# A change to a kernel

A Trainium2 kernel in raw Bass. Each change is traced through the code before it is run; then its result is given, and at the end why.

## The inputs

The reference program's inputs, by name, type and shape:

~~~text
L0_attn_x: float32 [4, 512, 512]
L0_attn_Wq: float32 [512, 2048]
L0_attn_Wk: float32 [512, 2048]
L0_attn_Wv: float32 [512, 2048]
L0_attn_Wa: float32 [512, 2048]
L0_attn_ba: float32 [2048]
L0_attn_Wb: float32 [512, 16]
L0_attn_bb: float32 [16]
L0_attn_Wg: float32 [512, 2048]
L0_attn_Wo: float32 [2048, 512]
L0_attn_cqw: float32 [2048, 1, 4]
L0_attn_cqb: float32 [2048]
L0_attn_ckw: float32 [2048, 1, 4]
L0_attn_ckb: float32 [2048]
L0_attn_cvw: float32 [2048, 1, 4]
L0_attn_cvb: float32 [2048]
L0_attn_ln_w: float32 [128]
L0_attn_ln_b: float32 [128]
L0_ffn_W_up: float32 [2048, 512]
L0_ffn_W_gate: float32 [2048, 512]
L0_ffn_W_down: float32 [512, 2048]
~~~

## The kernel

This version passes the check below. Parts that the changes do not touch are left out, as marked.

~~~python
import numpy as np
import concourse.bass as bass
from concourse import mybir
from contextlib import ExitStack
F32 = mybir.dt.float32
F32R = mybir.dt.float32r
ALU = mybir.AluOpType
ACT = mybir.ActivationFunctionType
AX = mybir.AxisListType
P = 128
B, S, HID = 4, 512, 512
NH, DV, KW = 16, 128, 4
E = 2048
HB = NH * B
CH = 32
NCH = S // CH
BL = 8
NBL = CH // BL
PAIRS = BL * (BL - 1) // 2
# ... lines 20 to 34 left out
    def sem(self, name):
        return self.ctx.enter_context(self.nc.semaphore(f"{self.phase}_{name}"))
# ... lines 37 to 41 left out
def projections(nc, x, w_mats, ba, wb, bb, conv_w, conv_b, scr):
    with ExitStack() as ctx:
# ... lines 44 to 55 left out
        outs = {n: m.sb(f"o_{n}", [P, NCH, B, CH]) for n in ("q", "k", "ng", "vt", "A", "g")}
# ... lines 57 to 65 left out
        s_x = [m.sem(f"x{i}") for i in range(4)]
# ... lines 67 to 78 left out
        s_y = m.sem("y")
# ... lines 80 to 86 left out
        s_ng = m.sem("ng")
# ... lines 88 to 90 left out
        s_st = {n: m.sem(f"st_{n}") for n in ("q", "k", "ng", "vt", "A", "g", "r")}
# ... lines 92 to 104 left out
        def _(sp):
            for i in range(NT):
                if i >= 4:
                    sp.wait_ge(s_xt, i - 3)
                sp.dma_start(x_in[:, i % 4, :, :], x_rows[i, :, :].rearrange("p (k d) -> p k d", k=KT)).then_inc(s_x[i % 4], 16)
# ... lines 110 to 130 left out
            def head(h, first, left):
                if not first:
                    sp.wait_ge(s_st["ng"], 16 * h)
                sp.dma_start(outs["ng"][:, :, :, :].rearrange("p c b t -> p (c b t)"),
# ... lines 135 to 138 left out
                store("ng")
# ... lines 140 to 163 left out
        def _(pool):
# ... lines 165 to 175 left out
            def head(h, first):
                n = [0]
                def step(ins):
# ... lines 179 to 181 left out
                def mul(out, in0, in1, after=None):
                    if after:
                        pool.wait_ge(s_pr, N_PR * h + after)
                    return step(nc.gpsimd.tensor_tensor(out, in0, in1, ALU.mult))
# ... lines 186 to 191 left out
                step(nc.gpsimd.memset(to(tI, mid), 1.0))
                step(nc.gpsimd.tensor_copy(to(tI, mid - 1), at(av, mid - 1)))
# ... lines 194 to 196 left out
                step(nc.gpsimd.tensor_copy(to(tI, 5), at(ra, 4)))
# ... lines 198 to 200 left out
                step(nc.gpsimd.tensor_copy(to(tA, 2), at(ra, 3)))
                k = mul(to(tA, 0), to(tA, 1), at(ra, 1), k)
                step(nc.gpsimd.tensor_copy(to(tA, 4), at(av, 4)))
# ... lines 204 to 213 left out
                step(nc.gpsimd.tensor_copy(rv[:, 1, :, :, 0:1], rv[:, 0, :, :, 0:1]))
# ... lines 215 to 219 left out
        def _(act):
# ... lines 221 to 236 left out
            def head(h, first, more):
# ... lines 238 to 242 left out
                def rows(mat):
# ... lines 244 to 247 left out
                    for b in range(B):
                        act.wait_ge(s_mm, TILES * h + PER_MAT * mat + b + 1)
                        nc.scalar.activation(y[YB[mat]][:, b, KW - 1:], bank[PER_MAT * mat + b][:, :], ACT.Copy).then_inc(s_y, 1)
# ... lines 251 to 286 left out
        def _(pe):
            pe.wait_ge(s_id, 2)
            for i in range(NT):
                pe.wait_ge(s_x[i % 4], 16 * (i // 4 + 1))
# ... lines 291 to 296 left out
            def product(out, mat, b):
                passes = [(w_hi, x_hi), (w_hi, x_lo), (w_lo, x_hi)]
                for k in range(KT):
                    for n, (w, xx) in enumerate(passes):
                        last = nc.tensor.matmul(out, w[:, mat, k, :], xx[:, k, b * S:(b + 1) * S],
# ... lines 302 to 307 left out
            def head(h, first):
                for mat in range(5):
                    pe.wait_ge(s_wlo, 5 * h + mat + 2)
                    for b in range(B):
                        j = PER_MAT * mat + b
                        before = j - 5
                        if before < 0 and j == 0:
                            if not first:
                                pe.wait_ge(s_y, 12 * h)
# ... lines 317 to 320 left out
                        else:
                            pe.wait_ge(s_y, 12 * h + before - PER_MAT + 1)
# ... lines 323 to 327 left out
        def _(dve):
# ... lines 329 to 344 left out
            def scaled_v(h):
                dve.wait_ge(s_silu, 3 * h + 1)
                dve.wait_ge(s_pr, N_PR * (h + 1))
                for b in range(B):
                    out = outs["vt"][:, :, b, :]
                    last = nc.vector.scalar_tensor_tensor(out=out, in0=tile(cv[CV[V]], b), scalar=float(DV) ** 0.5, in1=out,
                                                          op0=ALU.mult, op1=ALU.mult)
                last.then_inc(s_vt, 1)
            def head(h, first, more):
# ... lines 354 to 357 left out
                def taps_of(mat):
                    n = CV[mat]
                    dve.wait_ge(s_y, 12 * h + 4 * n + 4)
# ... lines 361 to 368 left out
                    nc.vector.tensor_scalar(out, yy[:, :, KW - 1:], tap(KW - 1), bias, ALU.mult, ALU.add).then_inc(s_tap, 1)
                    for k in range(KW - 1):
                        dve.wait_ge(s_tap, 12 * h + KW * n + k + 1)
                        nc.vector.scalar_tensor_tensor(out=out, in0=yy[:, :, k:k + S], scalar=tap(k), in1=out,
                                                       op0=ALU.mult, op1=ALU.add).then_inc(s_tap, 1)
                    split(mat)
                for b in range(B):
                    dve.wait_ge(s_mm, TILES * h + PER_MAT * A + b + 1)
                    nc.vector.tensor_scalar(av[:, b, :], bank[PER_MAT * A + b][:, :], ba_sb[:, bass.ds(h, 1)], Z_MIN,
                                            ALU.add, ALU.max).then_inc(s_z, 1)
                dve.wait_ge(s_exp, h + 1)
                nc.vector.tensor_scalar(ra[:, :, :], ra[:, :, :], 1.0, None, ALU.add).then_inc(s_ra, 1)
                dve.wait_ge(s_ra, h + 1)
                dve.wait_ge(s_bb, 16 * h + 16)
                for b in range(B):
                    out = outs["ng"][:, :, b, :]
                    last = nc.vector.scalar_tensor_tensor(out=out, in0=tile(ra, b), scalar=-1.0 / DV, in1=out,
                                                          op0=ALU.mult, op1=ALU.mult)
                last.then_inc(s_ng, 1)
                split(A)
                taps_of(V)
                taps_of(Q)
                scaled_v(h)
                taps_of(K)
                split(G)
            head(0, True, True)
            with dve.Fori(1, NH - 1) as h:
                head(h, False, True)
            head(NH - 1, False, False)
def recurrence(nc, scr):
    GR = HB // 4
    off = [sum(BL - 1 - i for i in range(j)) for j in range(BL)]
    HALF, QUART = HB // 2, HB // 4
    with ExitStack() as ctx:
        m = Mem(nc, ctx, "pb")
        kq = [m.sb(f"kq{i}", [P, 2, HB, CH]) for i in range(2)]
        ng = m.sb("ng", [P, HB, CH])
        rr = [m.sb(f"rr{i}", [P, 2, HB, NBL]) for i in range(2)]
        vt = m.sb("vt", [P, HB, CH])
        W = m.sb("W", [P, HB, CH])
        O = [m.sb(f"O{i}", [P, HB, CH]) for i in range(2)]
        X = m.sb("X", [P, HB, CH])
        XT = m.sb("XT", [P, GR, P])
        KTr = m.sb("KT", [P, GR, P])
        Gm = m.sb("Gm", [P, GR, 2, 4, CH])
        mask = m.sb("mask", [P, 2, 4, CH])
        crow = m.sb("crow", [P, HALF, P])
        UT = m.sb("UT", [P, HB, P])
        gst = m.sb("gst", [CH, 2, 512])
        gb = [m.sb(f"gb{i}", [P, HB, PAIRS]) for i in range(NBL)]
        tmp = m.sb("tmp", [P, HB, BL - 1])
        ident = m.sb("ident", [P, P])
        warm = m.sb("warm", [P, 512], mybir.dt.bfloat16)
        ps = [m.ps(f"ps{i}") for i in range(8)]
        psT, psD, wx = ps[0:2], ps[2:6], ps[6:8]
        w_of = [t[:, 0:HALF * BL].rearrange("p (h t) -> p h t", t=BL) for t in wx]
        x_of = [t[:, HALF * BL:2 * HALF * BL].rearrange("p (h t) -> p h t", t=BL) for t in wx]
        s_id = m.sem("id")
        s_mask = m.sem("mask")
        s_kq = [m.sem(f"kq{i}") for i in range(2)]
        s_ngl = m.sem("ngl")
        s_rl = [m.sem(f"rl{i}") for i in range(2)]
        s_vl = m.sem("vl")
        s_crl = m.sem("crl")
        s_cr = m.sem("cr")
        s_cw = m.sem("cw")
        s_xc = m.sem("xc")
        s_gw = [m.sem(f"gw{i}") for i in range(2)]
        s_gc = m.sem("gc")
        s_gb = [m.sem(f"gb{i}") for i in range(NBL)]
        s_tp = m.sem("tp")
        s_te = m.sem("te")
        s_dp = m.sem("dp")
        s_de = m.sem("de")
# ... lines 443 to 448 stand in the diff
        s_tk = m.sem("tk")
        s_wn = m.sem("wn")
        s_rs = m.sem("rs")
        s_us = m.sem("us")
        s_os = [m.sem(f"os{i}") for i in range(2)]
        T_START, T_CH = 12, 32
        T_GRAM = [4, 9, 12, 13]
        T_KT = [20, 21, 26, 27]
        T_XT, T_XT_LAST = [0, 5, 10, 14, 18, 22, 28, 30], [0, 4, 8, 10, 12, 14, 16, 18]
        t_xt = lambda n, hf, more: (T_XT if more else T_XT_LAST)[2 * n + hf]
        t_later = lambda hf, more: 2 + (5 if more else 4) * hf
        t_first = lambda hf: 16 + 8 * hf
        D_START, D_CH = 10, 32
        d_cross = lambda n, hf, more: 26 + hf if n == NBL - 1 and more else 2 * n + hf
# ... lines 463 to 475 stand in the diff
                sp.dma_start(flat(dst), flat(scr[name][c, :, :, :])).then_inc(sem, 16)
            def load_kq(c, p):
                load(kq[p][:, 0, :, :], "k", c, s_kq[p])
                load(kq[p][:, 1, :, :], "q", c, s_kq[p])
                for i in range(2):
                    sp.dma_start(flat(rr[p][:, i, :, :]), scr["r"][i, c, :, :, :, :].rearrange("p h b n -> p (h b n)")).then_inc(s_rl[p], 16)
            def load_crow(c, hf):
                sp.dma_start(flat(crow[:, :, :]), scr["crow"][c, HALF * hf:HALF * (hf + 1), :].rearrange("h v -> (h v)").partition_broadcast(P)).then_inc(s_crl, 16)
            def write_gram(c, at, j):
                sp.wait_ge(s_te, at + 1 + 4)
                sp.dma_start(scr["gram"][c, 0:CH * HB * CH].rearrange("(j x) -> j x", j=CH)[:, 512 * j:512 * j + 512],
                             gst[:, j % 2, :]).then_inc(s_gw[j % 2], 16)
            def compact(c):
                for k in range(2):
                    sp.wait_ge(s_gw[k], 32 * (c + 1))
                row = HB * CH
                with nc.allow_non_contiguous_dma(reason="compaction to the pairs, once per chunk"):
                    for j in range(BL - 1):
                        first = j * row + j + 1
                        src = scr["gram"][c, first:first + NBL * (BL * row + BL)].rearrange("(n s) -> n s", n=NBL)[:, 0:row]
                        sp.dma_start(scr["pairs"][c, :, :, off[j]:off[j + 1]],
                                     src.rearrange("n (h t) -> n h t", t=CH)[:, :, 0:BL - 1 - j]).then_inc(s_gc, 16)
            def load_gb(c, n):
                sp.dma_start(flat(gb[n][:, :, :]), scr["pairs"][c, n, :, :].rearrange("h k -> (h k)").partition_broadcast(P)).then_inc(s_gb[n], 16)
            def chunk(c, p, more, more2):
                at = T_START + T_CH * c
                if more:
                    write_gram(c + 1, at + T_GRAM[0], 0)
                    write_gram(c + 1, at + T_GRAM[1], 1)
                    sp.wait_ge(s_us, 8 * c + 4)
                    load_crow(c, 1)
                    write_gram(c + 1, at + T_GRAM[2], 2)
                    write_gram(c + 1, at + T_GRAM[3], 3)
                    compact(c + 1)
                    sp.wait_ge(s_wv, 2 * c + 2)
                    load(vt[:, :, :], "vt", c + 1, s_vl)
                    sp.wait_ge(s_gc, 16 * (BL - 1) * (c + 2))
# ... lines 513 to 531 stand in the diff
            load_kq(0, 0)
            sp.dma_start(all_decays, scr["r"][1, :, :, :, :, :].rearrange("c p h b n -> p c (h b n)")).then_inc(s_cr, 16)
            for j in range(4):
                write_gram(0, j, j)
            load(vt[:, :, :], "vt", 0, s_vl)
            compact(0)
            load(ng[:, :, :], "ng", 0, s_ngl)
            sp.wait_ge(s_gc, 16 * (BL - 1))
            for n in range(NBL):
                load_gb(0, n)
            sp.wait_ge(s_te, 8 + 4)
            sp.dma_start(scr["crow"].rearrange("c h v -> h c v"), decay_rows).then_inc(s_cw, 16)
            load_kq(1, 1)
            sp.wait_ge(s_cw, 16)
            load_crow(0, 0)
            with sp.Fori(0, NCH // 2 - 1) as i:
                for p in range(2):
                    chunk(i * 2 + p, p, True, True)
            chunk(NCH - 2, 0, True, False)
            chunk(NCH - 1, 1, False, False)
            for p in range(2):
                sp.wait_ge(s_os[p], 8 * NCH + 16 * p)
        def over_chunks(eng, chunk):
            with eng.Fori(0, NCH // 2 - 1) as i:
                for p in range(2):
                    chunk(i * 2 + p, i, p, True)
            chunk(NCH - 2, NCH // 2 - 1, 0, True)
            chunk(NCH - 1, NCH // 2 - 1, 1, False)
        @block.gpsimd
        def _(pool):
            tt = nc.gpsimd.tensor_tensor
            make_identity(nc, pool, ident, s_id)
# ... lines 564 to 570 stand in the diff
            nc.gpsimd.affine_select(out=mask[:, :, :, :], in_=mask[:, :, :, :], compare_op=ALU.is_ge, fill=0.0, base=0,
                                    pattern=[[0, 2], [-CH, 4], [0, CH]], channel_multiplier=1).then_inc(s_mask, 1)
            pool.wait_ge(s_mask, 2)
            nc.gpsimd.affine_select(out=mask[:, 0, :, :], in_=mask[:, 0, :, :], compare_op=ALU.is_ge, fill=0.0, base=0,
                                    pattern=[[CH, 4], [1, CH]], channel_multiplier=-1).then_inc(s_mask, 1)
            rows = mask[:, 1, :, :].rearrange("p i (n t) -> p i n t", t=BL)
            nc.gpsimd.affine_select(out=rows, in_=rows, compare_op=ALU.is_ge, fill=0.0, base=BL - 1,
                                    pattern=[[CH, 4], [BL, NBL], [0, BL]], channel_multiplier=-1).then_inc(s_mask, 1)
            def masked(made, w, hf):
                pool.wait_ge(s_te, made + 4)
                for a, steps in enumerate(window(w)):
                    gm = Gm[:, 8 * hf:8 * hf + 8, a, :, steps]
                    by = mask[:, a, :, steps].unsqueeze(1).broadcast_to([P, 8, 4, steps.stop - steps.start])
                    tt(gm, gm, by, ALU.mult).then_inc(s_gm, 1)
            def decay(e):
                uu = UT[:, 8 * e:8 * e + 8, :]
                tt(uu, uu, crow[:, 8 * (e % 4):8 * (e % 4) + 8, :], ALU.mult).then_inc(s_us, 1)
            def less_v(c, at, hf):
                pool.wait_ge(s_vl, 16 * c + 16)
# ... lines 590 to 596 stand in the diff
                    pool.wait_ge(s_crl, 32 * c + 16)
# ... lines 598 to 621 stand in the diff
            over_chunks(pool, chunk)
        @block.scalar
        def _(act):
            def copy_t(at, j, out):
# ... lines 626 to 632 stand in the diff
                    act.wait_ge(s_gw[j % 2], 16 * (2 * c + j // 2))
                act.wait_ge(s_tp, at + t + 1)
                nc.scalar.activation(gst[:, j % 2, :], psT[t % 2][0:CH, :], ACT.Copy).then_inc(s_te, 1)
            def copy_key(at, first, w, hf):
                for j in range(2):
                    act.wait_ge(s_tp, at + first + j + 1)
                    src = psT[(first + j) % 2][:, :].rearrange("p (g a i t) -> p g a i t", g=4, a=2, i=4)
                    g = 8 * hf + 4 * j
                    for a, steps in enumerate(window(w)):
                        part = slice(16 - (steps.stop - steps.start), 16)
                        last = nc.scalar.activation(Gm[:, g:g + 4, a, :, steps], src[:, :, 1 - a, :, part], ACT.Copy)
                    last.then_inc(s_te, 1)
            def chunk(c, i, p, more):
                at = T_START + T_CH * c
                def copy_kt(j):
                    copy_t(at, T_KT[j], KTr[:, 4 * j:4 * j + 4, :])
                for n in range(NBL):
                    for hf in range(2):
                        copy_x(c, n, hf)
                        for j in range(2):
                            g = 8 * hf + 4 * j
                            copy_t(at, t_xt(n, hf, more) + j, XT[:, g:g + 4, :])
                        if n == 0:
                            copy_key(at, t_later(hf, more), 1, hf)
                        if not more:
                            continue
                        if n == 0:
                            copy_gram(at, T_GRAM[hf], hf, c + 1)
                        if (n, hf) == (1, 0):
                            copy_gram(at, T_GRAM[2], 2, c + 1)
                            copy_gram(at, T_GRAM[3], 3, c + 1)
                        if (n, hf) == (1, 1):
                            copy_key(at, t_first(0), 0, 0)
                        if (n, hf) == (2, 0):
                            copy_kt(0)
                            copy_kt(1)
                        if (n, hf) == (2, 1):
                            copy_key(at, t_first(1), 0, 1)
                            copy_kt(2)
                            copy_kt(3)
            for j in range(4):
                copy_gram(0, j, j, 0, True)
            for j in range(4):
                act.wait_ge(s_tp, 4 + j + 1)
                nc.scalar.activation(decay_rows[:, 4 * j:4 * j + 4, :], psT[j % 2][0:HB, :].rearrange("p (c v) -> p c v", c=4), ACT.Copy).then_inc(s_te, 1)
            for hf in range(2):
                copy_key(0, 8 + 2 * hf, 0, hf)
            over_chunks(act, chunk)
        @block.tensor
        def _(pe):
            pe.wait_ge(s_id, 3)
            def bank_t(at, j):
                pe.wait_ge(s_te, at + j + 3)
                return psT[j % 2]
            def bank_d(at, j):
                pe.wait_ge(s_de, at + j + 1)
                return psD[j % 4]
            def busy(bank, count):
                for _ in range(count):
                    nc.tensor.matmul(bank[:, :], warm[:, 0:P], warm[:, :], start=True, stop=True)
            def transposes(at, j, srcs):
# ... lines 694 to 696 left out
                last.then_inc(s_tp, 1)
            def gram(at, t, p, j):
# ... lines 699 to 702 left out
                last.then_inc(s_tp, 1)
            def key_products(at, first, p, w, hf):
                for j in range(2):
# ... lines 706 to 710 left out
                    last.then_inc(s_tp, 1)
            def state_products(at, d, p, j, by=1, fill=0):
# ... lines 713 to 717 left out
                last.then_inc(s_dp, by)
            def chunk(c, i, p, more):
                at_t, at_d = T_START + T_CH * c, D_START + D_CH * c
                def x_transposes(n, hf):
                    if FILL[2 * n + hf]:
                        busy(bank_t(at_t, t_xt(n, hf, more)), FILL[2 * n + hf])
                    pe.wait_ge(s_xc, 2 * (NBL * c + n) + hf + 1)
                    if n:
                        pe.wait_ge(s_rs, 6 * c + 2 * (n - 1) + hf + 1)
                    for j in range(2):
                        g = 8 * hf + 4 * j
                        transposes(at_t, t_xt(n, hf, more) + j, [flat(X[:, 4 * g + 4 * q:4 * g + 4 * q + 4, :]) for q in range(4)])
                def cross(n, hf):
# ... lines 731 to 733 left out
                    pe.wait_ge(s_te, at_t + t_xt(n, hf, more) + 2 + 4)
# ... lines 735 to 740 left out
                    last.then_inc(s_dp, 1)
                def state(r):
                    pe.wait_ge(s_te, at_t + t_xt(NBL - 1, r // 2, more) + r % 2 + 1 + 4)
                    for together in ((0, 1), (2, 3)):
                        pe.wait_ge(s_de, at_d + D_STATE[r] + together[-1] + 1)
                        banks = {i: psD[(D_STATE[r] + i) % 4] for i in together}
                        for q in range(4):
                            for i in together:
# ... lines 749 to 751 left out
                                if q == 3:
                                    last.then_inc(s_dp, 1)
                def key_transposes(j):
                    transposes(at_t, T_KT[j], [flat(kq[p][:, 0, 4 * g:4 * g + 4, :]) for g in range(4 * j, 4 * j + 4)])
                for n in range(NBL if not more else NBL - 1):
                    for hf in range(2):
# ... lines 758 to 770 left out
                        if (n, hf) == (1, 1):
                            key_products(at_t, t_first(0), 1 - p, 0, 0)
                        if (n, hf) == (2, 0):
                            key_transposes(0)
                            key_transposes(1)
                        if (n, hf) == (2, 1):
                            key_products(at_t, t_first(1), 1 - p, 0, 1)
                            key_transposes(2)
                            key_transposes(3)
                if more:
                    x_transposes(NBL - 1, 0)
                    busy(bank_d(at_d, D_STATE[0]), 4)
                    state(0)
                    x_transposes(NBL - 1, 1)
                    state(1)
                    for r in range(2):
                        pe.wait_ge(s_de, at_d + D_STATE[r] + 4 + 4)
                        for j in (2 * r, 2 * r + 1):
                            state_products(at_d, D_S[j], 1 - p, j, fill=1)
                        state(2 + r)
                    for hf in range(2):
                        busy(bank_d(at_d, d_cross(NBL - 1, hf, more)), 2)
                        cross(NBL - 1, hf)
                    for j in range(4, 8):
                        state_products(at_d, D_S[j], 1 - p, j, fill=2)
            pe.wait_ge(s_kq[0], 32)
            for j in range(4):
                gram(0, j, 0, j)
            pe.wait_ge(s_te, 4)
            for j in range(4):
                state_products(D_START - D_CH, D_S_FIRST[j], 0, j, by=3 if j == 3 else 1)
            pe.wait_ge(s_cr, 16)
            for j in range(NCH // 4):
                bank = bank_t(0, 4 + j)
                for q in range(4):
                    decays = all_decays[:, 4 * j + q, :].rearrange("p (h n) -> p h n", n=NBL)[:, :, NBL - 1]
                    last = nc.tensor.transpose(bank[0:HB, q * P:(q + 1) * P], decays, ident[:, :])
                last.then_inc(s_tp, 1)
            for hf in range(2):
                key_products(0, 8 + 2 * hf, 0, 0, hf)
            for j in range(4, 8):
                state_products(D_START - D_CH, D_S_FIRST[j], 0, j)
            over_chunks(pe, chunk)
        @block.vector
        def _(dve):
            tt = nc.vector.tensor_tensor
            blocks = lambda t: t.rearrange("p h (n t) -> p h n t", t=BL)
            groups = lambda t: t.rearrange("p (g i) t -> p g i t", i=4)
            def tile(at, j):
                dve.wait_ge(s_dp, at + j + 1)
                return psD[j % 4]
            def start(at, d, p, j, by=1):
                hf, q = j // 4, j % 4
                src = tile(at, d)[:, :].rearrange("p (h a t) -> p h a t", h=8, a=2)
                hs = slice(8 * j, 8 * j + 8)
                cr = rr[p][:, 1, hs, :].unsqueeze(3).broadcast_to([P, 8, NBL, BL])
                tt(w_of[hf][:, 8 * q:8 * q + 8, :], src[:, :, 0, 0:BL], rr[p][:, 1, hs, 0:1].broadcast_to([P, 8, BL]), ALU.mult)
                tt(blocks(W[:, hs, :])[:, :, 1:, :], blocks(src[:, :, 0, :])[:, :, 1:, :], cr[:, :, 1:, :], ALU.mult)
                tt(blocks(O[p][:, hs, :]), blocks(src[:, :, 1, :]), cr, ALU.mult).then_inc(s_de, by)
            def first_v(at, d, c, hf):
                dve.wait_ge(s_vl, 16 * c + 16)
# ... lines 832 to 862 stand in the diff
                    src = tile(at, d_cross(n, hf, more))[:, :].rearrange("p (g a i t) -> p g a i t", g=8, a=2, i=4)
                    hs = slice(HALF * hf, HALF * (hf + 1))
                    if n + 1 < NBL:
                        rb = groups(rr[p][:, 0, hs, n + 1:n + 2]).broadcast_to([P, 8, 4, BL])
                        tt(groups(w_of[hf]), src[:, :, 1, :, :], rb, ALU.mult).then_inc(s_tk, 1)
                    oo = groups(O[p][:, hs, BL * n:BL * (n + 1)])
                    tt(oo, oo, src[:, :, 0, :, :], ALU.add).then_inc(s_de, 1)
                    if n + 1 < NBL:
                        dve.wait_ge(s_tk, 6 * c + 2 * n + hf + 1)
                        dve.wait_ge(s_wv, 2 * c + hf + 1)
                        tt(w_of[hf], w_of[hf], W[:, hs, BL * (n + 1):BL * (n + 2)], ALU.add).then_inc(s_wn, 1)
                def state(r):
                    dve.wait_ge(s_us, 8 * c + 2 * (r + 1))
                    for i in range(4):
                        uu = UT[:, 16 * r:16 * r + 16, :].rearrange("p (q i) v -> p q i v", i=4)[:, :, i, :]
                        tt(uu, uu, tile(at, D_STATE[r] + i)[:, :].rearrange("p (q v) -> p q v", q=4), ALU.add).then_inc(s_de, 1)
                for j in range(4, 8):
                    start(at - D_CH, D_S[j], p, j)
                first_v(at - D_CH, D_S[7], c, 1)
                for n in range(NBL):
                    for hf in range(2):
                        if n:
                            cross(n - 1, hf)
                        if n or hf:
                            solve(c, n, hf)
                if not more:
                    cross(NBL - 1, 0)
                    cross(NBL - 1, 1)
                    return
                state(0)
                state(1)
                dve.wait_ge(s_rl[1 - p], 32 * (i + p) + 32)
                dve.wait_ge(s_os[1 - p], 16 * (i + 1))
                for r in range(2):
                    start(at, D_S[2 * r], 1 - p, 2 * r)
# ... lines 898 to 904 stand in the diff
            dve.wait_ge(s_rl[0], 32)
# ... lines 906 to 912 stand in the diff
    with ExitStack() as ctx:
        m = Mem(nc, ctx, "pc")
        wo_more = [m.sb(f"wo_in{i}", [P, 4, HID]) for i in range(2)]
        wo_hi = m.sb("wo_hi", [P, NH, HID], F32R)
        wo_lo = m.sb("wo_lo", [P, NH, HID], F32R)
        o_in = [m.sb(f"o_in{i}", [P, NH, CT]) for i in range(2)]
        g_first = m.sb("g_first", [P, NH, CT])
        a_first = m.sb("a_first", [P, NH, CT])
        x_in = [m.sb(f"x_in{i}", [P, HID]) for i in range(2)]
        nrm = m.sb("nrm", [P, NH, DV])
        og = [m.sb(f"og{i}", [P, NH, CT]) for i in range(2)]
        og_hi = [m.sb(f"og_hi{i}", [P, NH, CT], F32R) for i in range(2)]
        og_lo = m.sb("og_lo", [P, NH, CT], F32R)
        lnw = m.sb("lnw", [P, 1])
        lnb = m.sb("lnb", [P, 1])
        eps = m.sb("eps", [P, 1])
        ident = m.sb("ident", [P, P])
        sums = m.sb("sums", [P, NH])
        mu = m.sb("mu", [P, NH])
        nmu = m.sb("nmu", [P, NH])
        ssq = m.sb("ssq", [P, NH])
        dev = m.sb("dev", [P, NH])
        rstd = m.sb("rstd", [P, NH])
        shift = m.sb("shift", [P, NH])
        rs = m.sb("rs", [P, HID])
        bn = m.sb("bn", [P, 6])
        bn_all = m.sb("bn_all", [P, NCH, 6])
        none = m.sb("none", [P, 3])
        ps = [m.ps(f"ps{i}") for i in range(8)]
        s_c = m.sem("c")
        s_id = m.sem("id")
        s_wl = [m.sem(f"wl{i}") for i in range(4)]
        s_wh = m.sem("wh")
        s_wo = m.sem("wo")
        s_o = [m.sem(f"o{i}") for i in range(2)]
        s_a = [m.sem(f"a{i}") for i in range(2)]
        s_oa = m.sem("oa")
        s_g = [m.sem(f"g{i}") for i in range(2)]
        s_x = [m.sem(f"x{i}") for i in range(2)]
        s_t = m.sem("t")
        s_sum = m.sem("sum")
        s_mu = m.sem("mu")
        s_sq = m.sem("sq")
        s_dev = m.sem("dev")
        s_rstd = m.sem("rstd")
        s_shift = m.sem("shift")
        s_nv = m.sem("nv")
        s_na = m.sem("na")
        s_b = m.sem("b")
        s_ev = m.sem("ev")
        s_gm = m.sem("gm")
        s_hi = m.sem("hi")
        s_lo = m.sem("lo")
        s_p = m.sem("p")
        s_r = m.sem("r")
        s_res = m.sem("res")
        s_bn = m.sem("bn")
        s_st = m.sem("st")
        wo_in = [t[:, :, :].rearrange("p (h y) t -> p h (y t)", h=4) for t in (og[0], g_first)] + [t[:, :, :] for t in wo_more]
# ... lines 972 to 977 left out
        def _(sp):
            flat = lambda t: t.rearrange("p h t -> p (h t)")
            def load(dst, name, c, sem):
                sp.dma_start(flat(dst[:, :, :]), flat(scr[name][c, :, :, :])).then_inc(sem, 16)
            def load_x(c, p):
                for b in range(B):
                    sp.dma_start(x_in[p][b * CH:(b + 1) * CH, :], x.rearrange("b (c t) d -> c b t d", t=CH)[c, b, :, :]).then_inc(s_x[p], 16)
            load(o_in[0], "o", 0, s_o[0])
            load(a_in[0], "A", 0, s_a[0])
# ... lines 987 to 990 left out
            load(o_in[1], "o", 1, s_o[1])
# ... lines 992 to 994 left out
            load(a_in[0], "A", 2, s_a[0])
            sp.wait_ge(s_t, 4)
            load(o_in[0], "o", 2, s_o[0])
            sp.wait_ge(s_wo, 8)
            load(g_in[0], "g", 0, s_g[0])
            sp.wait_ge(s_wo, 12)
            load(a_in[1], "A", 1, s_a[1])
            sp.wait_ge(s_wo, 16)
            load(g_in[1], "g", 1, s_g[1])
            sp.wait_ge(s_t, 8)
            load(o_in[1], "o", 3, s_o[1])
            sp.wait_ge(s_gm, 4)
            load(g_in[0], "g", 2, s_g[0])
            sp.wait_ge(s_oa, 2)
            load(a_in[1], "A", 3, s_a[1])
            sp.wait_ge(s_oa, 3)
            load(a_in[0], "A", 4, s_a[0])
            def loads(k, p, left):
                if left >= 4:
                    sp.wait_ge(s_t, 4 * k + 12)
                    load(o_in[p], "o", k + 4, s_o[p])
                if left >= 3:
                    sp.wait_ge(s_gm, 4 * k + 8)
                    load(g_in[1 - p], "g", k + 3, s_g[1 - p])
# ... lines 1019 to 1021 left out
                if left >= 5:
                    sp.wait_ge(s_oa, k + 4)
                    load(a_in[1 - p], "A", k + 5, s_a[1 - p])
# ... lines 1025 to 1030 left out
        def _(pool):
# ... lines 1032 to 1036 left out
            def scaled(c, i, p):
                pool.wait_ge(s_o[p], 16 * i + 16)
                pool.wait_ge(s_a[p], 16 * i + 16)
                nc.gpsimd.tensor_tensor(o_in[p][:, :, :], o_in[p][:, :, :], a_in[p], ALU.mult).then_inc(s_oa, 1)
# ... lines 1041 to 1143 left out
        def _(dve):
            dve.wait_ge(s_c, 33)
            def means(c):
                for j in range(4):
                    dve.wait_ge(s_t, 4 * c + j + 1)
                    nc.vector.tensor_reduce(sums[:, 4 * j:4 * j + 4], ps[j][:, :].rearrange("p (h v) -> p h v", h=4), AX.X, ALU.add).then_inc(s_sum, 1)
                dve.wait_ge(s_sum, 4 * c + 4)
                nc.vector.tensor_scalar(nmu[:, :], sums[:, :], -1.0 / DV, None, ALU.mult).then_inc(s_mu, 1)
                nc.vector.tensor_scalar(mu[:, :], sums[:, :], 1.0 / DV, None, ALU.mult).then_inc(s_mu, 1)
            def normal(c, first=False):
# ... lines 1154 to 1156 left out
                nc.vector.tensor_tensor(shift[:, :], nmu[:, :], rstd[:, :], ALU.mult).then_inc(s_shift, 1)
                for j in range(2, 4):
                    for h in range(4 * j, 4 * j + 4):
                        last = nc.vector.tensor_scalar(nrm[:, h, :], ps[j][:, (h % 4) * P:(h % 4 + 1) * P], mu[:, h:h + 1], rstd[:, h:h + 1],
                                                       ALU.subtract, ALU.mult)
                    last.then_inc(s_nv, 1)
            def gate(c, i, p):
                dve.wait_ge(s_g[p], 16 * i + 16)
                for j in range(4):
                    dve.wait_ge(s_ev, 4 * c + j + 1)
                    nc.vector.tensor_tensor(four(og[p], j), four(og[p], j), g_in[p][:, 4 * j:4 * j + 4, :].rearrange("p h t -> p (h t)"), ALU.mult).then_inc(s_gm, 1)
# ... lines 1168 to 1171 left out
            def residual(c, i, p):
                dve.wait_ge(s_p, c + 1 + 2)
                dve.wait_ge(s_x[p], 64 * i + 64)
                dve.wait_ge(s_st, c + 1)
                nc.vector.tensor_tensor(rs[:, :], ps[6 + p][:, :], x_in[p][:, :], ALU.add).then_inc(s_r, 1)
                dve.wait_ge(s_r, c + 1 + 2)
                nc.vector.bn_stats(bn[:, :], rs[:, :]).then_inc(s_bn, 1)
                nc.vector.tensor_tensor(res[:, bass.ds(c, 1), :], ps[6 + p][:, :].unsqueeze(1), x_in[p][:, :].unsqueeze(1), ALU.add).then_inc(s_res, 1)
# ... lines 1180 to 1214 left out
def ternary(nc, mats, tern, scales):
    NP = E * HID // P // HID
    COUNT = float(E * HID)
    with ExitStack() as ctx:
# ... lines 1219 to 1287 left out
        def _(dve):
            for i in range(3):
                dve.wait_ge(s_abs, 4 * i + 4)
                nc.vector.tensor_reduce(tot[:, i:i + 1], part[:, i, :], AX.X, ALU.add).then_inc(s_tot, 1)
                dve.wait_ge(s_sum, i + 1)
                nc.vector.tensor_scalar(scales[:, i:i + 1], ps[i % 2][:, 0:1], 1.0 / COUNT, 1e-8, ALU.mult, ALU.add).then_inc(s_sc, 1)
                dve.wait_ge(s_sc, 3 * i + 1)
                nc.vector.tensor_scalar(half[:, i, 0:1], scales[:, i:i + 1], 0.5, None, ALU.mult).then_inc(s_sc, 1)
                nc.vector.tensor_scalar(half[:, i, 1:2], scales[:, i:i + 1], -0.5, None, ALU.mult).then_inc(s_sc, 1)
# ... lines 1297 to 1310 left out
def feed_forward(nc, tern, scales, res, stat, out):
    EB = E // 512
    with ExitStack() as ctx:
# ... lines 1314 to 1349 left out
        s_rs = m.sem("rs")
        s_y = m.sem("y")
# ... lines 1352 to 1356 left out
        def _(sp):
            with sp.Fori(0, NCH // 2) as i:
                for p in range(2):
                    c = i * 2 + p
                    sp.wait_ge(s_y, c + 1)
# ... lines 1362 to 1410 left out
        def _(pe):
# ... lines 1412 to 1419 left out
            def up_gate(c, p, e):
                pe.wait_ge(s_xl, c + 1)
                pe.wait_ge(s_h, EB * c + e + (2 - 1))
                for n in range(2):
                    for k in range(KT):
                        for q, xx in enumerate((xT_hi[p], xT_lo[p])):
                            last = nc.tensor.matmul(ps[2 * (e % 2) + n][:, :], xx[:, k, :], tern[n][:, k, e * 512:(e + 1) * 512],
# ... lines 1427 to 1467 left out
        def _(dve):
# ... lines 1469 to 1474 left out
            def x1(c, p):
                nc.vector.tensor_scalar(x1s[p][:, :], tile(res, c), stat[:, bass.ds(c, 1), 0:1].rearrange("p o d -> p (o d)"),
                                        rstd[:, bass.ds(c, 1)], ALU.subtract, ALU.mult).then_inc(s_x1, 1)
# ... lines 1478 to 1480 left out
            def hidden(c, e):
                dve.wait_ge(s_si, EB * c + e + 1)
                nc.vector.scalar_tensor_tensor(out=hid[e % 2][:, :], in0=ps[2 * (e % 2) + 1][:, :], scalar=scales[:, 1:2], in1=sil[e % 2][:, :],
                                               op0=ALU.mult, op1=ALU.mult).then_inc(s_h, 1)
# ... lines 1485 to 1487 left out
            def output(c, i, p):
# ... lines 1489 to 1491 left out
                nc.vector.scalar_tensor_tensor(out=ys[p][:, :], in0=ps[6][:, :], scalar=scales[:, 2:3], in1=x1s[p][:, :],
                                               op0=ALU.mult, op1=ALU.add).then_inc(s_r, 1)
# ... lines 1494 to 1521 left out
            def last_norm(c, p):
                dve.wait_ge(s_sd, c + 2)
                nc.vector.reciprocal(rs[:, :], sd[:, :]).then_inc(s_rs, 1)
                dve.wait_ge(s_rs, c + 1)
                nc.vector.tensor_scalar(ys[p][:, :], ys[p][:, :], mv[:, 0:1], rs[:, 0:1], ALU.subtract, ALU.mult).then_inc(s_y, 1)
# ... lines 1527 to 1536 left out
def layer(nc, x, Wq, Wk, Wv, Wa, ba, Wb, bb, Wg, Wo, cqw, cqb, ckw, ckb, cvw, cvb, ln_w, ln_b, W_up, W_gate, W_down, out):
    scr = {n: nc.dram_tensor(f"scratch_{n}", (NCH, P, NH, CT), F32, kind="Internal").ap() for n in ("q", "k", "ng", "vt", "A", "g", "o")}
    scr["beta"] = nc.dram_tensor("scratch_beta", (NH, TOK), F32, kind="Internal").ap()
    scr["r"] = nc.dram_tensor("scratch_r", (2, NCH, P, NH, B, NBL), F32, kind="Internal").ap()
    scr["crow"] = nc.dram_tensor("scratch_crow", (NCH, HB, P), F32, kind="Internal").ap()
    scr["gram"] = nc.dram_tensor("scratch_gram", (NCH, (BL - 1) * HB * CH + NBL * (BL * HB * CH + BL)), F32, kind="Internal").ap()
    scr["pairs"] = nc.dram_tensor("scratch_pairs", (NCH, NBL, HB, PAIRS), F32, kind="Internal").ap()
# ... lines 1544 to 1572 left out
~~~

## The check

Each version is built for the chip and then run in the instruction-level simulator with its race detector on. The run must end, and the outputs must be finite and agree with the reference within bounds. A version can fail by a data race, a semaphore race, a deadlock, NaN or inf, wrong values, a read of memory that it has not written, or a refusal by the build. The simulator fills memory that was never written with NaN and refuses most reads of bytes that still belong to an earlier tile.

## Change 1, to the kernel above

~~~diff
--- before.py
+++ after.py
@@ -443,6 +443,8 @@
         s_gm = m.sem("gm")
         s_w = m.sem("w")
         s_x = m.sem("x")
+        s_y = m.sem("y")
+        s_m = m.sem("m")
         s_mul = m.sem("mul")
         s_add = m.sem("add")
         s_wv = m.sem("wv")
@@ -463,13 +465,13 @@
         D_STATE = [6, 10, 16, 22]
         D_S = [14, 15, 20, 21, 28, 29, 30, 31]
         D_S_FIRST = [22, 23, 24, 25, 28, 29, 30, 31]
-        FILL = [0, 0, 0, 2, 4, 0, 2, 10]
+        FILL = [0, 0, 0, 0, 2, 0, 2, 4]
         all_decays = Gm[:, :, :, :, :].rearrange("p g a i t -> p (g a i t)").rearrange("p (c x) -> p c x", c=NCH)
         decay_rows = crow[0:HB, 0:NCH, :]
         block = ctx.enter_context(nc.Block())
         flat = lambda t: t.rearrange("p h t -> p (h t)")
         window = lambda w: (slice(16 * w, 16 * w + 16), slice(max(16 * w - BL, 0), 16 * w + BL))
-        solved = lambda c, n: 4 * BL * (NBL * c + n + 2)
+        solved = lambda c, n: 4 * (NBL * c + n + 2)
         @block.sync
         def _(sp):
             def load(dst, name, c, sem):
@@ -513,19 +515,19 @@
                     for n in range(2):
                         sp.wait_ge(s_x, solved(c, n))
                         load_gb(c + 1, n)
-                if more2:
-                    sp.wait_ge(s_us, 8 * (c + 1))
-                    load_crow(c + 1, 0)
                 if more:
                     sp.wait_ge(s_x, solved(c, 2))
                     load_gb(c + 1, 2)
+                    sp.wait_ge(s_y, 2 * NBL * (c + 1))
+                    load(ng[:, :, :], "ng", c + 1, s_ngl)
                 if more2:
                     sp.wait_ge(s_tp, at + T_KT[3] + 1)
                     sp.wait_ge(s_wn, 6 * c + 6)
                     load_kq(c + 2, p)
+                    sp.wait_ge(s_us, 8 * (c + 1))
+                    load_crow(c + 1, 0)
                 if more:
                     sp.wait_ge(s_x, solved(c, 3))
-                    load(ng[:, :, :], "ng", c + 1, s_ngl)
                     load_gb(c + 1, 3)
                 sp.wait_ge(s_de, D_START + D_CH * c + d_cross(NBL - 1, 1, more) + 1 + 4)
                 sp.dma_start(flat(scr["o"][c, :, :, :]), flat(O[p][:, :, :])).then_inc(s_os[p], 16)
@@ -564,7 +566,7 @@
             nc.gpsimd.memset(warm[:, :], 1.0).then_inc(s_id, 1)
             nc.gpsimd.memset(UT[:, :, :], 0.0).then_inc(s_te, 4)
             nc.gpsimd.memset(O[1][:, :, :], 0.0).then_inc(s_os[1], 16)
-            nc.gpsimd.memset(X[:, :, :], 0.0).then_inc(s_x, 4 * BL)
+            nc.gpsimd.memset(X[:, :, :], 0.0).then_inc(s_x, 4)
             nc.gpsimd.memset(tmp[:, :, :], 0.0).then_inc(s_de, 4)
             nc.gpsimd.memset(mask[:, :, :, :], 1.0).then_inc(s_mask, 1)
             pool.wait_ge(s_mask, 1)
@@ -590,7 +592,16 @@
                 pool.wait_ge(s_de, at + 4)
                 ww = W[:, HALF * hf:HALF * (hf + 1), BL:]
                 tt(ww, ww, vt[:, HALF * hf:HALF * (hf + 1), BL:], ALU.subtract).then_inc(s_wv, 1)
+            def with_gates(c, n):
+                pool.wait_ge(s_ngl, 16 * (c + 1))
+                pool.wait_ge(s_gb[n], 16 * (c + 1))
+                for t in range(BL - 1):
+                    w = BL - 1 - t
+                    pairs = gb[n][:, :, off[t]:off[t] + w]
+                    last = tt(pairs, pairs, ng[:, :, BL * n + t + 1:BL * (n + 1)], ALU.mult)
+                last.then_inc(s_m, 1)
             def chunk(c, i, p, more):
+                with_gates(c, 0)
                 less_v(c, D_START + D_CH * c - 6, 0)
                 pool.wait_ge(s_rl[p], 32 * i + 32)
                 if more:
@@ -598,24 +609,29 @@
                     pool.wait_ge(s_dp, D_START + D_CH * c - 6)
                     decay(0)
                     decay(1)
-                for n in range(NBL):
+                less_v(c, D_START + D_CH * c, 1)
+                with_gates(c, 1)
+                for n in range(NBL - 1):
                     for hf in range(2):
-                        if n + 1 < NBL:
-                            pool.wait_ge(s_tp, T_START + T_CH * c + t_xt(n, hf, more) + 2)
-                            xx = X[:, HALF * hf:HALF * (hf + 1), 0:BL * (n + 1)]
-                            by = rr[p][:, 0, HALF * hf:HALF * (hf + 1), n + 1:n + 2].broadcast_to([P, HALF, BL * (n + 1)])
-                            tt(xx, xx, by, ALU.mult).then_inc(s_rs, 1)
-                        if (n, hf) == (0, 0):
-                            less_v(c, D_START + D_CH * c, 1)
+                        pool.wait_ge(s_tp, T_START + T_CH * c + t_xt(n, hf, more) + 2)
+                        xx = X[:, HALF * hf:HALF * (hf + 1), 0:BL * (n + 1)]
+                        by = rr[p][:, 0, HALF * hf:HALF * (hf + 1), n + 1:n + 2].broadcast_to([P, HALF, BL * (n + 1)])
+                        tt(xx, xx, by, ALU.mult).then_inc(s_rs, 1)
                         if n == 0:
                             masked(T_START + T_CH * c + t_later(hf, more) + 2, 1, hf)
-                        if (n, hf) in ((1, 1), (2, 1)) and more:
-                            masked(T_START + T_CH * c + t_first(n - 1) + 2, 0, n - 1)
-                        if n + 1 < NBL and more:
-                            if (n, hf) == (1, 0):
-                                pool.wait_ge(s_crl, 32 * c + 32)
-                                pool.wait_ge(s_dp, D_START + D_CH * c)
-                            decay(2 + 2 * n + hf)
+                            if more:
+                                decay(2 + hf)
+                        if (n, hf) == (1, 0):
+                            with_gates(c, 2)
+                        if (n, hf) == (1, 1):
+                            with_gates(c, 3)
+                if more:
+                    pool.wait_ge(s_crl, 32 * c + 32)
+                    pool.wait_ge(s_dp, D_START + D_CH * c)
+                    for e in range(4, 8):
+                        decay(e)
+                    for hf in range(2):
+                        masked(T_START + T_CH * c + t_first(hf) + 2, 0, hf)
             pool.wait_ge(s_mask, 4)
             for hf in range(2):
                 masked(8 + 2 * hf + 2, 0, hf)
@@ -626,7 +642,7 @@
                 act.wait_ge(s_tp, at + j + 1)
                 nc.scalar.activation(out, psT[j % 2][:, :].rearrange("p (g k) -> p g k", g=4), ACT.Copy).then_inc(s_te, 1)
             def copy_x(c, n, hf):
-                act.wait_ge(s_x, 4 * BL * (NBL * c + n + 1) + 2 * BL * (hf + 1))
+                act.wait_ge(s_x, 4 * (NBL * c + n + 1) + 2 * (hf + 1))
                 nc.scalar.activation(X[:, HALF * hf:HALF * (hf + 1), BL * n:BL * (n + 1)], x_of[hf], ACT.Copy).then_inc(s_xc, 1)
             def copy_gram(at, t, j, c, fresh=False):
                 if j >= 2 or not fresh:
@@ -832,31 +848,29 @@
                 dve.wait_ge(s_de, at + d + 1 + 4)
                 tt(w_of[hf], w_of[hf], vt[:, HALF * hf:HALF * (hf + 1), 0:BL], ALU.subtract).then_inc(s_w, 1)
             def solve(c, n, hf):
-                m28 = 28 * (NBL * c + n) + 14 * hf
-                x0 = 4 * BL * (NBL * c + n + 1) + 2 * BL * hf
+                k = 2 * (NBL * c + n) + hf
                 if n == 0:
                     dve.wait_ge(s_w, 2 * c + hf + 1)
                 else:
                     dve.wait_ge(s_wn, 6 * c + 2 * (n - 1) + hf + 1)
-                dve.wait_ge(s_gb[n], 16 * (c + 1))
+                if n == 0:
+                    dve.wait_ge(s_ngl, 16 * (c + 1))
+                ws, xs = w_of[hf], x_of[hf]
+                tt(xs, ws, ng[:, HALF * hf:HALF * (hf + 1), BL * n:BL * (n + 1)], ALU.mult).then_inc(s_y, 1)
+                dve.wait_ge(s_m, NBL * c + n + 1)
+                dve.wait_ge(s_y, k + 1)
                 quarters = [(q, slice(QUART * q, QUART * (q + 1)), slice(QUART * (2 * hf + q), QUART * (2 * hf + q + 1))) for q in range(2)]
-                ws, xs = w_of[hf], x_of[hf]
-                for t in range(BL):
-                    step = BL * n + t
+                for t in range(BL - 1):
                     w = BL - 1 - t
                     for q, qs, hs in quarters:
                         if t:
-                            dve.wait_ge(s_add, m28 + 2 * (t - 1) + q + 1)
-                        tt(xs[:, qs, t], ng[:, hs, step], ws[:, qs, t], ALU.mult).then_inc(s_x, 1)
-                    if not w:
-                        break
-                    for q, qs, hs in quarters:
-                        dve.wait_ge(s_x, x0 + 2 * t + q + 1)
+                            dve.wait_ge(s_add, 12 * k + 2 * (t - 1) + q + 1)
                         tt(tmp[:, hs, 0:w], gb[n][:, hs, off[t]:off[t] + w], xs[:, qs, t:t + 1].broadcast_to([P, QUART, w]),
                            ALU.mult).then_inc(s_mul, 1)
                     for q, qs, hs in quarters:
-                        dve.wait_ge(s_mul, m28 + 2 * t + q + 1)
-                        tt(ws[:, qs, t + 1:BL], ws[:, qs, t + 1:BL], tmp[:, hs, 0:w], ALU.add).then_inc(s_add, 1)
+                        dve.wait_ge(s_mul, 14 * k + 2 * t + q + 1)
+                        done, by = (s_add, 1) if w > 1 else (s_x, 1)
+                        tt(xs[:, qs, t + 1:BL], xs[:, qs, t + 1:BL], tmp[:, hs, 0:w], ALU.add).then_inc(done, by)
             def chunk(c, i, p, more):
                 at = D_START + D_CH * c
                 def cross(n, hf):
@@ -898,7 +912,6 @@
                     start(at, D_S[2 * r + 1], 1 - p, 2 * r + 1)
                     state(2 + r)
                 first_v(at, D_S[3], c + 1, 0)
-                dve.wait_ge(s_ngl, 16 * c + 32)
                 solve(c + 1, 0, 0)
                 cross(NBL - 1, 0)
                 cross(NBL - 1, 1)
@@ -906,7 +919,6 @@
             for j in range(4):
                 start(D_START - D_CH, D_S_FIRST[j], 0, j, 3 if j == 3 else 1)
             first_v(D_START - D_CH, D_S_FIRST[3], 0, 0)
-            dve.wait_ge(s_ngl, 16)
             solve(0, 0, 0)
             over_chunks(dve, chunk)
 def attention_out(nc, x, wo, ln_w, ln_b, scr, res, stat):
~~~

### Trace

1. Hunks in order.
- New semaphores s_y and s_m.
- FILL shrinks, so there are fewer warm matmuls.
- `solved` becomes 4*(NBL*c+n+2).
- SP: the ng load moves up behind a wait on s_y. The `s_us >= 8*(c+1)` wait with load_crow(c+1, 0) moves to after load_kq(c+2, p).
- The X memset now adds 4 to s_x.
- Pool: new `with_gates` multiplies ng into gb. less_v(…,1) comes earlier, decays 4..7 and the first-window masks go to the chunk's end, and decays 2, 3 sit at n == 0.
- copy_x gets new s_x thresholds.
- `solve` forms xs = ws*ng once, then updates xs in PSUM for t = 0..6.
- Two DVE waits on s_ngl go and one enters solve.

2. Arithmetic. Before, x_t = ng_t*w_t and w_u += g[t,u]*x_t. After, x_u = ng_u*w_u + (ng_u*g[t,u])*x_t. In with_gates, off[t] holds w = 7-t pairs with u = t+1..7, and ng is sliced BL*n+t+1 : BL*(n+1), also 7-t wide. For t=0 that is 7 against 7; for t=6 it is 1 against 1. The values are the same up to rounding.

3. Counts. Each solve gives s_y 1, s_mul 7*2=14, s_add 6*2=12 (t=0..5) and s_x 2 (t=6, w=1). With k=0, the wait at t=6, q=1 is 10+1+1=12, which matches. With k=9 the base is 108, nine solves of 12. For s_x, (c,n)=(0,0) starts at 4, half 0 reaches 6 and half 1 reaches 8. copy_x waits 4+2=6 and 4+4=8, and solved(0,0)=8. For (0,3), the memset and four blocks give 4+16=20, and solved(0,3)=20. These agree.

4. Operands of solve. The first product reads ws (PSUM) and ng (SBUF). The tmp product reads gb (SBUF) and xs (PSUM). The add reads xs and tmp. Each has one PSUM tensor input, as the Trainium skill's PSUM page demands, and writes fp32. with_gates touches only gb and ng in SBUF, which is legal for GpSimd.

5. Same-engine hazards in solve. The xs product is followed by `dve.wait_ge(s_y, k + 1)`. Each tmp product at t>0 waits s_add of t-1, which covers both reading xs[t] and overwriting tmp. At t=0, is tmp free of the same half's last add, which now signals only s_x? Between them lies cross(n-1, hf), or the states at a chunk border. Their s_dp comes from PE after ACT's copies, and those follow copy_x's wait on s_x. It is ordered.

6. ng overwritten too early? SP waits `s_y >= 2*NBL*(c+1)`. For c=0 that is 8, the xs product of solve(0,3,1). DVE reads of ng are then complete. Pool's last read is with_gates(0,3), giving s_m=4, and solve(0,3,0) waited for 4 before solve(0,3,1) was issued. Both readers are covered.

7. gb reuse: load_gb(c+1,n) waits solved(c,n), after all tmp products. Those followed the s_m wait for Pool's in-place writes. The s_gb and s_ngl targets are 16*(c+1), one load per chunk, and the next load follows the consumers. There is no ambiguous wait here.

8. Deadlock? DVE's solve(c+1,0,0) needs s_m 4(c+1)+1, from Pool's next chunk. Pool must first finish decays 4..7 and the masks of chunk c. The decays need s_crl 32c+32, and load_crow(c,1) needs s_us 8c+4, reached by decay(3) at (0,1). s_dp and s_te come from PE and ACT before that solve. The ng load needs only s_y 8c+8, earlier on DVE. with_gates(c,3) needs gb[3], loaded by SP in its previous chunk. No cycle is visible.

9. Decays and crow: decays 0..3 use the first half of crow and finish before load_crow(c,1). Decays 4..7 wait 32c+32, and load_crow(c+1,0) still waits 8(c+1). For UT, decays 4..7 wait `s_dp >= D_START + D_CH*c` as before. The masks keep their s_gm order: later 0, later 1, first 0, first 1. Window 0 and window 1 cover disjoint columns, so the next chunk's copy_key of window 1 cannot touch a late first mask.

10. The moved s_us wait: what else did it order? load_kq(c+2, p) also writes all of rr[p]: `sp.dma_start(flat(rr[p][:, i, :, :]), ...)`. Pool reads rr[p][:, 0, …, n+1:n+2] while scaling X, last at n=2 with column 3. Before, decays 6 and 7 stood behind the (2,0) and (2,1) scalings, so s_us = 8(c+1) reported those reads done, and SP waited for it before load_kq. Now load_kq comes first.

11. Do the remaining waits cover it? Take c=0, p=0, at_t=12.
- Pool's scaling (2,1) starts once s_tp reaches 12+22+2=36 and signals only s_rs=6.
- SP waits `s_tp >= at + T_KT[3] + 1` = 40. PE's slots up to 27 include x_transposes(2,1) at 22, whose s_rs wait is 2*1+1+1=4. The waits for s_rs 5 and 6 belong to x_transposes(3,0) and (3,1), slots 28 and 30, after slot 27. So s_tp=40 proves only s_rs 4.
- `s_wn >= 6` is cross(2,1) on DVE. It needs PE's cross(2,1), whose visible wait is s_te for XT, the copy taken before scaling. PE's printed tail starts with x_transposes(3,0) after the loop that holds cross(2,·).
- `s_y >= 8` adds solve(0,3,0), whose s_m=4 comes from with_gates(0,3), placed at (1,1), before the n=2 scalings in Pool's queue.
- s_x solved(0,2), s_wv and s_gc are earlier still.
Nothing printed reports the n=2 scalings to SP. Lines 731 to 740 of cross are partly left out; a wait on s_rs there would not be needed by its data, and it is not seen.

12. The later `s_us` wait stands behind the DMA issue, so it does not help. The DMA write of rr[0] for chunk 2 and Pool's read of rr[0] column 3 in chunk 0 are unordered, and this repeats for each c up to 13. In time the read probably comes first, because a whole DVE solve lies between, so values would likely stay right. A detector that works by ordering would still report it.

13. Weighing: the arithmetic, counts, ng and gb reuse and progress all close. The open fault is the lost order between Pool's n=2 scaling and the reload of rr[p] in load_kq(c+2, p). The forecast is a data race in the first chunk; a pass remains possible if an unseen wait covers it.

Verdict before the run: it fails with a data race (chance of passing: 24 in 100).

### Result

The version failed with a data race.

~~~text
RaceCondition: Single-core race (core 0)
WRITE(pb_rr0) without proper synchronization with prior op READ(pb_rr0) which is Pool instruction #406, but this WRITE is only synchronized with Pool instructions through #405. The current op is SDMA packets on HWDGE queue of SP (qSPDynamicHW) engines 0,1,2,3,4,5,6,7,8,9,10,11,12,13,14,15 (#300 on engine 0).
Prior Instruction I-2366 :  PL TensorTensor wait:S[pb_tp]>=R[Pool_tmp_2363] out=[dt.float32@pb_X_set:[[2048, 128], [32, 32], [1, 24]]] in=[dt.float32@pb_X_set:[[2048, 128], [32, 32], [1, 24]], dt.float32@pb_rr0_set+3:[[512, 128], [4, 32], [0, 24]]] op=AluOpType.mult  update:S[pb_rs]++1
Current Instruction I-1970 :  SP DMACopy out=[dt.float32@pb_rr0_set:[[512, 128], [1, 256]], R64[SP_bcreg0_lo:SP_bcreg0_hi]] in=[dt.float32@scratch_r_set:R[SP_tmp_1968][[256, 128], [1, 256]], R64[SP_bcreg0_lo:SP_bcreg0_hi]] queue=qSPDynamicHW mode=Copy oob_is_err=True cce_op=AluOpType.bypass single_packet=False ant_dge_precooked=True  update:S[pb_rl0]+=16
~~~

## Trying a fix

Steps 10 and 11 found it: the DMA is `load_kq(c + 2, p)` reloading `rr0`. Pool #406, at `rr0_set+3` with 24 steps, is scaling (2,0), just behind `with_gates(c, 3)`. A repair must report both n = 2 scalings; Pool's count `s_rs` at 6c + 6 does, keeping the new order of loads.

~~~diff
--- before.py
+++ after.py
@@ -524,4 +524,5 @@
                     sp.wait_ge(s_tp, at + T_KT[3] + 1)
                     sp.wait_ge(s_wn, 6 * c + 6)
+                    sp.wait_ge(s_rs, 6 * c + 6)
                     load_kq(c + 2, p)
                     sp.wait_ge(s_us, 8 * (c + 1))
~~~

Pool gives `s_rs` six counts per chunk, the last from scaling (2,1), so the new wait covers every Pool read of `rr[p]`; `s_wn` covers DVE's. Later counts follow in Pool's order. The wait should not deadlock: that scaling needs `s_tp` only up to slot 23, below slot 27 already awaited, and `s_us` at 8c + 4 comes earlier. A second race, through the late masks or left-out lines, is the remaining risk; a pass is likely. Chance of passing: 87 in 100.

The patched version passed the check.

The pass confirms that the one added wait closes the reported race and that neither a deadlock nor a second race lay behind it; the patched version was not run on a chip. The patch cures the fault: Pool's sixth `s_rs` count of the chunk comes with its last read of `rr[p]`. What it gives up is that `load_kq(c + 2, p)` may no longer be issued before scaling (2,1) ends. No other printed place needs the same mend.

## Why change 1 failed

The rule that decides the case is in the code and the message: a DMA may overwrite a buffer only once a wait, direct or through other engines, proves its last reader on another engine done. In the passing kernel `s_us >= 8*(c+1)` stood before `load_kq` and gave that proof for Pool's reads of `rr[p]`, though its name speaks of the state. The Trainium skill's page "Trainium Architecture — The Big Picture" calls unsynced concurrent access to the same memory a real hazard, so a chip is exposed too.

The trace in hindsight. The cause was reached properly. Steps 10 and 11 decided it: the moved `s_us` wait, then `s_tp` = 40 proving only `s_rs` 4, and `s_m` = 4 placed before the n = 2 scalings. Recounted, these hold; step 11 began with scaling (2,1), while the reported read is that of (2,0).

Step 9 is loose in "decays 0..3 use the first half of crow". The tile `crow` has HALF = 32 rows, and `8 * (e % 4)` for e = 0 to 3 covers rows 0 to 31, all of them. The words hold only for `scr["crow"]`, whose first HALF rows of the chunk `load_crow(c, 0)` brings in. The waits it cites still close the reuse.

Step 11 left open whether unprinted lines of PE's `cross` wait on `s_rs`; the message settles that nothing ordered the pair. The timing remark in step 12 was a guess.

To carry over. When a semaphore wait moves behind a DMA issue, or its increments move to another place in their queue, list every buffer that the DMA overwrites. For each one, find a remaining wait that proves the last reader done, including readers the semaphore's name does not suggest.
